# A change to a kernel

A Trainium2 kernel in raw Bass. Each change is traced through the code before it is run; then its result is given, and at the end why.

## The inputs

From the reference program:

~~~python
kernel_name = 'mk_xattn_ffn_d1_seqx_r4_71cc5c'
~~~

The reference program's inputs, by name, type and shape:

~~~text
x: float32 [4, 1024, 256]
ctx_768: float32 [4, 64, 192]
L0_xattn_Wq: float32 [256, 1024]
L0_xattn_Wk: float32 [192, 1024]
L0_xattn_Wv: float32 [192, 1024]
L0_xattn_Wo: float32 [1024, 256]
L0_xattn_bo: float32 [256]
L0_ffn_gate_w: float32 [8, 256]
L0_ffn_gate_b: float32 [8]
L0_ffn_w1: float32 [8, 256, 352]
L0_ffn_b1: float32 [8, 352]
L0_ffn_w3: float32 [8, 256, 352]
L0_ffn_b3: float32 [8, 352]
L0_ffn_w2: float32 [8, 352, 256]
L0_ffn_b2: float32 [8, 256]
L0_ffn_sw1: float32 [256, 352]
L0_ffn_sb1: float32 [352]
L0_ffn_sw3: float32 [256, 352]
L0_ffn_sb3: float32 [352]
L0_ffn_sw2: float32 [352, 256]
L0_ffn_sb2: float32 [256]
~~~

## The kernel

This version passes the check below. Parts that the changes do not touch are left out, as marked.

~~~python
from contextlib import ExitStack
import concourse.bass as bass
from concourse import mybir
F32 = mybir.dt.float32
F32R = mybir.dt.float32r
BF16 = mybir.dt.bfloat16
I32 = mybir.dt.int32
ALU = mybir.AluOpType
ACT = mybir.ActivationFunctionType
AX = mybir.AxisListType
P = 128
BANK = 512
PADS = P
LN_EPS = 1e-5
LOWEST = -3.0e38
def wait(eng, sem, n):
    if not isinstance(n, int) or n > 0:
        eng.wait_ge(sem, n)
def xattn_moe(nc, x, ctx, Wq, Wk, Wv, Wo, bo, gate_w, gate_b, w1, b1, w3, b3, w2, b2,
              sw1, sb1, sw3, sb3, sw2, sb2, out):
    B, N, D = x.shape
    _, NK, DC = ctx.shape
    INNER = Wq.shape[1]
# ... lines 24 to 30 stand in the diff
    TPB = N // P
    KD = D // P
# ... lines 33 to 39 left out
    KH = H3 // P
    HR = H - (KH - 1) * P
# ... lines 42 to 50 stand in the diff
            return on.enter_context(nc.sbuf_tensor(name, shape, dt))
        def sem(name):
            return stack.enter_context(nc.semaphore(name))
        ident = sb("ident", [P, P], F32)
        gateT = sb("gateT", [P, KD, E], F32)
        gateb_bc = sb("gateb_bc", [P, E], F32)
        minus_half = sb("minus_half", [P, 1], F32)
# ... lines 58 to 70 stand in the diff
        ws13 = sb("ws13", [P, KD, 2 * H], F32, raw)
# ... lines 72 to 79 left out
        pre = ExitStack()
        wq_sb = sb("wq_sb", [P, KD, INNER], F32, pre)
        wkh = sb("wkh", [P, 2, INNER], F32R, pre)
        raw = ExitStack()
# ... lines 84 to 104 left out
        pre = ExitStack()
        raw = ExitStack()
# ... lines 107 to 111 left out
        wvh = sb("wvh", [P, 2, INNER], F32R, pre)
# ... lines 113 to 120 stand in the diff
        pTh = sb("pTh", [P, 2, HK], F32R, att)
# ... lines 122 to 130 left out
        hsum = sb("hsum", [P, 2, HEADS], F32, att)
# ... lines 132 to 146 stand in the diff
        mB = sb("mB", [P, NT, E], F32, math)
# ... lines 148 to 150 left out
        slot8 = sb("slot8", [P, NT, E], F32, math)
# ... lines 152 to 167 stand in the diff
        pref = sb("pref", [P, E], F32)
# ... lines 169 to 175 stand in the diff
        def sems(name):
            return [sem(name + "_even"), sem(name + "_odd")]
        def before(t):
            return 16 * (t // 2)
# ... lines 180 to 192 left out
        pre_w_lo = sem("pre_w_lo")
# ... lines 194 to 201 stand in the diff
        sw_hi = sem("sw_hi")
        sw_lo = sem("sw_lo")
        x_in = sems("x_in")
        xres_in = sems("xres_in")
# ... lines 206 to 228 left out
        x2_out = sems("x2_out")
# ... lines 230 to 235 left out
        xn2_out = sems("xn2_out")
# ... lines 237 to 243 left out
        chosen_ok = sem("chosen_ok")
# ... lines 245 to 263 stand in the diff
        UV_ok = sem("UV_ok")
# ... lines 265 to 267 left out
        H_ok = sem("H_ok")
# ... lines 269 to 278 stand in the diff
            s0 = (lag + 2) // 2 * 2
            s1 = s0 + (n - lead - s0) // per * per
            for s in range(-lead if begun is None else begun, s0):
                body(s, s % 2)
            loop(eng, s0, s1, body, per)
            for s in range(s1, n + lag):
                body(s, s % 2)
        def loop(eng, start, end, body, per):
            if start == end:
# ... lines 288 to 324 stand in the diff
        plan = [("C", 0, 0), ("C", 0, 1), ("W", 0, 0), ("K", 0, 0)]
# ... lines 326 to 344 left out
        def _(sp):
            def tile_step(s, par):
                t = s + 3
                if has(t, NT):
                    wait(sp, xn_ok, t - 1)
                    sp.dma_start(xin[:, (par + 1) % 2, :], x_rows[bass.ts(t, P), :]).then_inc(x_in[(par + 1) % 2], 16)
                t = s - 5
                if has(t, NT):
                    wait(sp, xn2_ok, t + 1)
                    sp.dma_start(xn2_dram[bass.ts(t, P), :], xn2[:, (par + 1) % 2, :]).then_inc(xn2_out[(par + 1) % 2], 16)
                t = s - 4
                if has(t, NT):
                    wait(sp, x2_ok, t + 1)
                    sp.dma_start(x2_dram[bass.ts(t, P), :], x2[:, par, :]).then_inc(x2_out[par], 16)
                t = s - 2
                if has(t, NT):
                    wait(sp, x2_ok, t - 1)
                    sp.dma_start(xres[:, par, :], x_rows[bass.ts(t, P), :]).then_inc(xres_in[par], 16)
# ... lines 363 to 371 left out
            sp.dma_start(bo_bc[:, :], bo.rearrange("(a d) -> a d", a=1).to_broadcast([P, D])).then_inc(small_in, 16)
            sp.dma_start(gateb_bc[:, :], gate_b.rearrange("(a d) -> a d", a=1).to_broadcast([P, E])).then_inc(small_in, 16)
# ... lines 374 to 376 left out
            sp.dma_start(bs13[:, 0:H], sb1.rearrange("(a d) -> a d", a=1).to_broadcast([P, H])).then_inc(small_in, 16)
            sp.dma_start(bs13[:, H:2 * H], sb3.rearrange("(a d) -> a d", a=1).to_broadcast([P, H])).then_inc(small_in, 16)
            sp.dma_start(ws13[:, :, 0:H], sw1.rearrange("(k p) h -> p k h", p=P)).then_inc(sw_in, 16)
            sp.dma_start(ws13[:, :, H:2 * H], sw3.rearrange("(k p) h -> p k h", p=P)).then_inc(sw_in, 16)
            sp.wait_ge(raw2_zero, 1)
            sp.dma_start(ws2[:, 0:KH - 1, :], sw2[0:(KH - 1) * P, :].rearrange("(c p) d -> p c d", p=P)).then_inc(sw_in, 16)
            sp.dma_start(ws2[0:HR, KH - 1, :], sw2[(KH - 1) * P:H, :]).then_inc(sw_in, 16)
            sp.dma_start(ws2[HR:HR + 1, KH - 1, :], sb2.rearrange("(a d) -> a d", a=1)).then_inc(sw_in, 16)
            tile_step(-1, 1)
# ... lines 386 to 433 stand in the diff
            pool.wait_ge(id_ok, 1)
            pool.affine_select(out=ident[:, :], in_=ident[:, :], compare_op=ALU.not_equal, fill=1.0, base=0,
                               pattern=[[-1, P]], channel_multiplier=1).then_inc(id_ok, 1)
            pool.memset(ws2[:, KH - 1, :], 0.0).then_inc(raw2_zero, 1)
            pool.memset(zeros[:, :], 0.0).then_inc(zeros_ok, 1)
# ... lines 439 to 448 stand in the diff
                    p = (par + 1) % 2
                    wait(pool, mv1_ok, t + 1)
                    wait(pool, nm1_ok, t - 1)
                    wait(pool, xn_ok, t - 1)
                    pool.tensor_tensor(rs1[:, p, 0:1], mv1[:, p, 1:2], eps[:, :], ALU.add).then_inc(eps1_ok, 1)
                    wait(pool, eps1_ok, t + 1)
                    pool.tensor_tensor(rs1[:, p, 1:2], rs1[:, p, 0:1], minus_half[:, :], ALU.pow).then_inc(rstd1_ok, 1)
                t = s - 5
                if has(t, NT):
                    p = (par + 1) % 2
                    wait(pool, mv2_ok, t + 1)
                    wait(pool, nm2_ok, t - 1)
                    wait(pool, xn2_ok, t - 1)
                    pool.tensor_tensor(rs2[:, p, 0:1], mv2[:, p, 1:2], eps[:, :], ALU.add).then_inc(eps2_ok, 1)
                    wait(pool, eps2_ok, t + 1)
                    pool.tensor_tensor(rs2[:, p, 1:2], rs2[:, p, 0:1], minus_half[:, :], ALU.pow).then_inc(rstd2_ok, 1)
                t = s - 2
                if has(t, NT):
                    p = par
                    wait(pool, inv_ok, t + 1)
                    heads = prob[:, p, :].rearrange("p (h k) -> p h k", k=NK)
                    pool.tensor_tensor(heads, heads, hinv[:, p, :].unsqueeze(2).to_broadcast([P, HEADS, NK]),
                                       ALU.mult).then_inc(norm_ok, 1)
                t = s - 3
                if has(t, NT):
                    p = (par + 1) % 2
                    wait(pool, xres_in[p], before(t) + 16)
                    pool.tensor_tensor(xres[:, p, :], xres[:, p, :], bo_bc[:, :], ALU.add).then_inc(xb_ok, 1)
# ... lines 477 to 487 left out
            pool.memset(ones[:, :], 1.0).then_inc(const_ok, 1)
            pool.memset(tri[:, :], 1.0).then_inc(const_ok, 1)
            pool.memset(upto[:, :, :], 1.0).then_inc(const_ok, 1)
            pool.iota(pref[:, :], pattern=[[-1, E]], base=E, channel_multiplier=0, allow_small_or_imprecise_dtypes=True).then_inc(const_ok, 1)
            pool.iota(tile128[:, :], pattern=[[P, NT]], base=0, channel_multiplier=0, allow_small_or_imprecise_dtypes=True).then_inc(const_ok, 1)
            pool.iota(unit_no[:, :], pattern=[[1, NU]], base=0, channel_multiplier=0, allow_small_or_imprecise_dtypes=True).then_inc(const_ok, 1)
            pool.wait_ge(const_ok, 11)
            pool.affine_select(out=tri[:, :], in_=tri[:, :], compare_op=ALU.is_gt, fill=0.0, base=0,
                               pattern=[[1, P]], channel_multiplier=-1).then_inc(const_ok, 1)
            pool.affine_select(out=upto[:, :, :], in_=upto[:, :, :], compare_op=ALU.is_ge, fill=0.0, base=0,
                               pattern=[[1, E], [-1, E]], channel_multiplier=0).then_inc(const_ok, 1)
            steps(pool, NT, 1, 5, tile_step, begun=1, per=6)
            for half in xn2_out + x2_out:
                pool.wait_ge(half, before(NT))
# ... lines 502 to 560 stand in the diff
                t = s - 6
                if has(t, NT):
# ... lines 563 to 565 left out
                    act.activation(xn2T[:, p, :], ps[:, 0, 0:D], ACT.Copy).then_inc(xn2T_ok, 1)
                t = s - 5
                if has(t, NT):
# ... lines 569 to 571 left out
                    wait(act, xn2_out[p], before(t))
                    act.activation(xn2[:, p, :], x2[:, p, :], ACT.Identity, bias=nm2[:, p, :],
                                   scale=rs2[:, p, 1:2]).then_inc(xn2_ok, 1)
                t = s + 1
                if has(t, NT):
# ... lines 577 to 579 left out
                    act.activation(xn[:, p, :], xin[:, p, :], ACT.Identity, bias=nm1[:, p, :],
                                   scale=rs1[:, p, 1:2]).then_inc(xn_ok, 1)
# ... lines 582 to 610 left out
            def high(kind, j):
                if j < NJ:
                    for sem_in, n in {"K": ((wk_in, 32),), "V": ((wv_in, 32),), "O": ((wo_in, 16),)}[kind]:
                        act.wait_ge(sem_in, n)
                    for out_, in_ in zip(w_pieces(kind, j, "high"), w_pieces(kind, j, "raw")):
                        last = act.activation(out_, in_, ACT.Copy)
                    last.then_inc(pre_w_hi, 1)
# ... lines 618 to 652 left out
# ... lines 653 to 682 stand in the diff
                    wait(act, Y_ok, t)
# ... lines 684 to 702 stand in the diff
                return ap.rearrange("p (h k) -> p h k", k=NK)
            def tile_step(s, par):
                t = s - 2
                if has(t, NT):
                    p = par
                    wait(dve, exp_ok, t + 1)
                    dve.tensor_reduce(hsum[:, p, 0:HS], heads(prob[:, p, 0:HS * NK]), AX.X, ALU.add).then_inc(sum_ok, 1)
# ... lines 710 to 713 left out
                if has(t, NT):
# ... lines 715 to 717 left out
                    dve.scalar_tensor_tensor(out=nm2[:, p, :], in0=mv2[:, p, 0:1], scalar=-1.0, in1=rs2[:, p, 1:2],
                                             op0=ALU.mult, op1=ALU.mult).then_inc(nm2_ok, 1)
                t = s + 1
                if has(t, NT):
# ... lines 722 to 724 left out
                    dve.scalar_tensor_tensor(out=nm1[:, p, :], in0=mv1[:, p, 0:1], scalar=-1.0, in1=rs1[:, p, 1:2],
                                             op0=ALU.mult, op1=ALU.mult).then_inc(nm1_ok, 1)
# ... lines 727 to 816 left out
# ... lines 817 to 833 stand in the diff
                t = s - 3
                if has(t, NALL):
                    wait(dve, hTh_ok, t + 1)
                    wait(dve, Y_ok, t)
# ... lines 838 to 844 stand in the diff
                            dve.wait_ge(b13_in, 32 * E)
# ... lines 846 to 850 left out
                    dve.tensor_tensor(uv[:, :, :], ps[:, 1 + 2 * p:3 + 2 * p, 0:H], bias, ALU.add).then_inc(bias_ok, 1)
# ... lines 852 to 866 stand in the diff
                ins.then_inc(rt, 1)
                dve.wait_ge(rt, linked[0])
            def over_e(ap):
                return ap.unsqueeze(2).to_broadcast([P, NT, E])
            dve.wait_ge(lg_ok, NT)
            dve.wait_ge(O_ok, NT)
            dve.wait_ge(const_ok, 13)
            link(dve.tensor_reduce(v32[:, 0, :], logits[:, :, :], AX.X, ALU.max))
            dve.tensor_tensor(mA[:, :, :], logits[:, :, :], over_e(v32[:, 0, :]), ALU.subtract).then_inc(rt_sub, 1)
            dve.wait_ge(rt_exp, 1)
            link(dve.tensor_reduce(v32[:, 1, :], score[:, :, :], AX.X, ALU.add))
# ... lines 878 to 891 left out
            dve.tensor_tensor(chosen[:, :, :], first[:, :, :], second[:, :, :], ALU.add).then_inc(chosen_ok, 1)
# ... lines 893 to 900 stand in the diff
            ends = v32[:, 4, 2 * E:3 * E]
# ... lines 902 to 913 left out
            link(dve.scalar_tensor_tensor(out=slot8[:, :, :], in0=begin.unsqueeze(1).to_broadcast([P, NT, E]),
                                          scalar=float(P), in1=ps[:, 6, 0:NT * E].rearrange("p (t e) -> p t e", e=E),
                                          op0=ALU.mult, op1=ALU.add))
# ... lines 917 to 929 stand in the diff
            link(dve.tensor_reduce(passed, big[:, :, :], AX.X, ALU.add))
            link(dve.tensor_scalar(expert_of[:, :], passed, float(E - 1), None, ALU.min))
            link(dve.memset(step_experts[:, :], 0))
# ... lines 933 to 941 stand in the diff
# ... lines 942 to 984 left out
            def tile_step(s, par):
# ... lines 986 to 1037 left out
                if has(t, NT):
# ... lines 1039 to 1042 left out
                    for k in range(KD):
# ... lines 1044 to 1050 stand in the diff
                    return parts[part][:, bass.ds(e, 1), k, cols].rearrange("p a n -> p (a n)")
                e_uv = e_y = None
# ... lines 1053 to 1067 stand in the diff
                    else:
                        wait(pe, sum_row_ok, t - 1)
                    w2s = (w2h, w2l) if is_routed(t, routed) else (ws2h, ws2l)
                    product(ps[:, 6 + p, 0:D],
                            lambda k, part: (hTh, hTl)[part][:, k * P:(k + 1) * P],
# ... lines 1073 to 1090 stand in the diff
                        last = pe.transpose(ps[:, 5, k * P:(k + 1) * P], hid[:, p, k * P:(k + 1) * P], ident[:, :])
# ... lines 1092 to 1100 stand in the diff
                                       lambda k, part: (uxTh, uxTl)[part][:, p, k * P:(k + 1) * P],
                                       lambda k, part: weights(w13, e_uv, k, part, slice(g * H, (g + 1) * H)), KD)
# ... lines 1103 to 1109 stand in the diff
            pe.matmul(ps[:, 6, 0:NT * E], tri[:, :], flat, start=True, stop=False, skip_group_check=True)
            for t in range(NT - 1):
                n = NT - 1 - t
                last = pe.matmul(ps[:, 6, (t + 1) * E:NT * E], ones[:, :],
                                 chosen[:, t:t + 1, :].to_broadcast([P, n, E]), start=False, stop=(t == NT - 2),
# ... lines 1115 to 1121 stand in the diff
def kernel(**inputs):
# ... lines 1123 to 1137 left out
~~~

## The check

Each version is built for the chip and then run in the instruction-level simulator with its race detector on. The run must end, and the outputs must be finite and agree with the reference within bounds. A version can fail by a data race, a semaphore race, a deadlock, NaN or inf, wrong values, a read of memory that it has not written, or a refusal by the build. The simulator fills memory that was never written with NaN and refuses most reads of bytes that still belong to an earlier tile. The race detector takes semaphore waits and drains, with what follows from them, as order. Queue order serves between TensorE's matmuls and transposes, except in the row-tile case below; on another engine it does not order a compute instruction's write after an earlier compute instruction's read, whatever the distance. It also counts as data races, when nothing orders them, two engines on one PSUM bank and 32-partition quadrant, reads included; two matmuls from different row tiles of one tiling mode into one bank and quadrant; and two Pool instructions in which different Q7 cores both read or both write the same 16 partitions, the cores being counted from each operand's start partition. A wait on an engine's compute instruction covers its earlier compute instructions. Most reads of SBUF or PSUM bytes last written under another tensor's name are refused, padding included.

## Change 1, to the kernel above

~~~diff
--- before.py
+++ after.py
@@ -24,7 +24,10 @@
     DH = 64
     HEADS = INNER // DH
     E, _, H = w1.shape
-    E_DVE = E // 4
+    E_DVE = E // 2
+    DISP = 3
+    XR = 8
+    RW = D + 2
     TOP = 2
     T = B * N
     NT = T // P
@@ -42,9 +45,9 @@
     NU = TOP * NT + E - 1
     assert HK == 2 * BANK and BK == 2 * P and D == 2 * P and NK == 64 and HR < P
     x_rows = x.rearrange("b n d -> (b n) d")
-    xn2_dram = nc.dram_tensor("xn2_scratch", [T + PADS, D], F32, kind="Internal").ap()
+    xn2_dram = nc.dram_tensor("xn2_scratch", [T, D], F32, kind="Internal").ap()
     x2_dram = nc.dram_tensor("x2_scratch", [T, D], F32, kind="Internal").ap()
-    slots_dram = nc.dram_tensor("slots_scratch", [P * NU, 2], I32, kind="Internal").ap()
+    xd_dram = nc.dram_tensor("dispatch_scratch", [P * NU, RW], F32, kind="Internal").ap()
     stack = ExitStack()
     with stack:
         def sb(name, shape, dt, on=stack):
@@ -58,13 +61,14 @@
         eps = sb("eps", [P, 1], F32)
         record = sb("record", [P, NT, TOP, 2], I32)
         slot = sb("slot", [P, TOP, NT], I32)
-        slot_col = sb("slot_col", [P, TOP, NT], I32)
-        slot_row = sb("slot_row", [P, TOP, NT], I32)
         expert_of = sb("expert_of", [P, NU], I32)
         step_experts = sb("step_experts", [P, NU + 4], I32)
-        slots = sb("slots", [P, NU, 2], I32)
-        idx_in = sb("idx_in", [P, 2, 1], I32)
-        idx_out = sb("idx_out", [P, 2, 1], I32)
+        pre = ExitStack()
+        vTh = sb("vTh", [P, 2, B, 2, NK], F32R, pre)
+        vTl = sb("vTl", [P, 2, B, 2, NK], F32R, pre)
+        pre.close()
+        yrow = sb("yrow", [P, 4, D], F32)
+        xr = sb("xr", [P, XR, RW], F32)
         ws13h = sb("ws13h", [P, KD, 2 * H], F32R)
         ws2h = sb("ws2h", [P, KH, D], F32R)
         raw = ExitStack()
@@ -113,8 +117,6 @@
         woh = sb("woh", [P, NJ, D], F32R, pre)
         ctxTh = sb("ctxTh", [P, 2, BK], F32R, pre)
         ctxTl = sb("ctxTl", [P, 2, BK], F32R, pre)
-        vTh = sb("vTh", [P, 2, B, 2, NK], F32R, pre)
-        vTl = sb("vTl", [P, 2, B, 2, NK], F32R, pre)
         pre.close()
         xres = sb("xres", [P, 2, D], F32, att)
         prob = sb("prob", [P, 2, HK], F32, att)
@@ -132,15 +134,8 @@
         nmax = sb("nmax", [P, 2, HEADS - HS], F32, att)
         hinv = sb("hinv", [P, 2, HEADS], F32, att)
         att.close()
-        w13h = sb("w13h", [P, E, KD, 2 * H], F32R)
-        w2h = sb("w2h", [P, E, KH, D], F32R)
-        raw = ExitStack()
-        w2_raw = sb("w2_raw", [P, E, KH, D], F32, raw)
-        w13_raw = sb("w13_raw", [P, E, KD, 2 * H], F32, raw)
-        raw.close()
-        w2l = sb("w2l", [P, E, KH, D], F32R)
         math = ExitStack()
-        sb("below_math", [P, E * KD * 2 * H - 3072 - 512], F32, math)
+        sb("below_math", [P, (E - 2) * KD * 2 * H], F32, math)
         mA = sb("mA", [P, NT, E], F32, math)
         score = sb("score", [P, NT, E], F32, math)
         biased = sb("biased", [P, NT, E], F32, math)
@@ -152,16 +147,21 @@
         big = sb("big", [P, NU, E], F32, math)
         v32 = sb("v32", [P, 8, NT], F32, math)
         math.close()
+        w13h = sb("w13h", [P, E, KD, 2 * H], F32R)
+        w2h = sb("w2h", [P, E, KH, D], F32R)
+        raw = ExitStack()
+        w2_raw = sb("w2_raw", [P, E, KH, D], F32, raw)
+        w13_raw = sb("w13_raw", [P, E, KD, 2 * H], F32, raw)
+        raw.close()
+        w2l = sb("w2l", [P, E, KH, D], F32R)
         w13l = sb("w13l", [P, E, KD, 2 * H], F32R)
         b13 = sb("b13", [P, E, 2 * H], F32)
-        xrow = sb("xrow", [P, 2, D], F32)
-        x2row = sb("x2row", [P, 2, D], F32)
         uxTh = sb("uxTh", [P, 2, D], F32R)
         uxTl = sb("uxTl", [P, 2, D], F32R)
         hid = sb("hid", [P, 2, H3], F32)
         hTh = sb("hTh", [P, H3], F32R)
         hTl = sb("hTl", [P, H3], F32R)
-        yrow = sb("yrow", [P, 2, D], F32)
+        uv = sb("uv", [P, 2, H], F32)
         logits = sb("logits", [P, NT, E], F32)
         tri = sb("tri", [P, P], BF16)
         ones = sb("ones", [P, P], BF16)
@@ -169,7 +169,6 @@
         upto = sb("upto", [P, E, E], F32)
         tile128 = sb("tile128", [P, NT], F32)
         unit_no = sb("unit_no", [P, NU], F32)
-        uv = sb("uv", [P, 2, H], F32)
         ps = stack.enter_context(nc.psum_tensor("ps", [P, 8, BANK], F32))
         def f32(ap):
             return ap.bitcast(F32)
@@ -194,8 +193,9 @@
         hid_one = sem("hid_one")
         pad2_zero = sem("pad2_zero")
         const_ok = sem("const_ok")
-        table_out = sem("table_out")
+        pattern_ok = sem("pattern_ok")
         pads_out = sem("pads_out")
+        xd_init = sem("xd_init")
         pre_pe = sem("pre_pe")
         pre_act = sem("pre_act")
         pre_dve = sem("pre_dve")
@@ -245,19 +245,18 @@
         rank_ok = sem("rank_ok")
         slot_ok = sem("slot_ok")
         eid_ok = sem("eid_ok")
-        scat_out = sem("scat_out")
-        slots_in = sem("slots_in")
-        idx_in_ok = sem("idx_in_ok")
-        idx_out_ok = sem("idx_out_ok")
+        rec_ok = sem("rec_ok")
+        disp_in = [sem(f"disp_in{i}") for i in range(DISP)]
+        scat_out = [sem(f"scat_out{i}") for i in range(DISP)]
         waited_dve = sem("waited_dve")
         waited_pool = sem("waited_pool")
-        raw_in = [sem("raw_in_even"), sem("raw_in_odd")]
+        raw_in = [sem(f"raw_in{e}") for e in range(E)]
         w_hi = sem("w_hi")
         w_lo = sem("w_lo")
         w_lo_pool = sem("w_lo_pool")
         b13_in = sem("b13_in")
-        row_in = sems("row_in")
-        gather_in = sems("gather_in")
+        xs_in = sems("xs_in")
+        xr_in = [sem(f"xr_in{i}") for i in range(XR)]
         X_ok = sem("X_ok")
         uxTh_ok = sem("uxTh_ok")
         uxTl_ok = sem("uxTl_ok")
@@ -269,10 +268,10 @@
         hTh_ok = sem("hTh_ok")
         hTl_ok = sem("hTl_ok")
         Y_ok = sem("Y_ok")
-        x2row_in = sems("x2row_in")
+        x2_in = [sem(f"x2_in{i}") for i in range(4)]
         sum_row_ok = sem("sum_row_ok")
         y_ok = sem("y_ok")
-        sum_row_out = sems("sum_row_out")
+        sum_row_out = [sem(f"sum_row_out{i}") for i in range(4)]
         y_out = sems("y_out")
         NALL = NT + NU
         def steps(eng, n, lead, lag, body, begun=None, per=2):
@@ -288,37 +287,21 @@
                 return
             with eng.Fori(0, (end - start) // per) as k:
                 for i in range(per):
-                    body(per * k + (start + i), i % 2)
-        def weight_loop(eng, start, end, body, weight):
-            if start == end:
-                return
-            with eng.Fori(0, (end - start) // 4) as k:
-                for i in range(4):
-                    body(4 * k + (start + i), i % 2)
-                    if i % 2:
-                        weight(2 * k + i // 2, i // 2, k)
+                    body(per * k + (start + i), i % 2 if per < 8 else i)
         LAG = 4
-        LOOP_FROM = LAG + 2
-        def expert_steps(eng, body, begun=0, per=4, routed_per=6, weights=(0, 0), weight=None):
-            w0 = LOOP_FROM + weights[0]
-            w1 = w0 + 2 * weights[1]
-            s1 = w1 + (NT - w1) // per * per
-            r0 = NT + LAG + 2
-            r1 = r0 + (NALL - r0) // routed_per * routed_per
-            def shared(s, par):
-                body(s, par, False)
-            for s in range(begun, LOOP_FROM):
-                body(s, s % 2, None)
-            loop(eng, LOOP_FROM, w0, shared, per)
-            weight_loop(eng, w0, w1, shared, weight)
-            loop(eng, w1, s1, shared, per)
-            for s in range(s1, r0):
-                body(s, s % 2, None)
-            loop(eng, r0, r1, lambda s, par: body(s, par, True), routed_per)
+        W0 = 4
+        def unit_steps(eng, body, begun=0):
+            for s in range(begun, 8):
+                body(s, s % 8)
+            loop(eng, 8, NT - 8, lambda s, m: body(s, m, False), 8)
+            for s in range(NT - 8, NT + 8):
+                body(s, s % 8)
+            r1 = NT + 8 + (NU - 8) // 8 * 8
+            loop(eng, NT + 8, r1, lambda s, m: body(s, m, True), 8)
             for s in range(r1, NALL + LAG):
-                body(s, s % 2, True)
+                body(s, s % 8)
         def is_routed(t, routed):
-            return t >= NT if routed is None else routed
+            return t >= NT if isinstance(t, int) else routed
         def has(t, n):
             return not isinstance(t, int) or 0 <= t < n
         halves = [(slice(0, DH), 0), (slice(DH, P), 1)]
@@ -386,48 +369,58 @@
             sp.wait_ge(pre_pe, NPRE)
             sp.wait_ge(pre_dve, NPRE)
             steps(sp, NT, 3, 5, tile_step, begun=0, per=6)
+            def dispatch_rows(t):
+                m = t % DISP
+                wait(sp, scat_out[m], 32 * (t // DISP))
+                sp.dma_start(xr[:, 2 + 2 * m:4 + 2 * m, 0:D],
+                             xn2_dram[t * P:(t + 1) * P, :].unsqueeze(1).to_broadcast([P, TOP, D])).then_inc(disp_in[m], 16)
+            def dispatch_record(t):
+                m = t % DISP
+                sp.dma_start(xr[:, 2 + 2 * m:4 + 2 * m, D:RW], record[:, t, :, :].bitcast(F32)).then_inc(disp_in[m], 16)
             for half in xn2_out + x2_out:
                 sp.wait_ge(half, before(NT))
+            sp.wait_ge(xd_init, 128)
+            sp.wait_ge(pads_out, 16)
+            for t in range(DISP):
+                dispatch_rows(t)
             sp.wait_ge(O_ok, NT)
             sp.wait_ge(lg_ok, NT)
             sp.wait_ge(x2_ok, NT)
-            def shared_step(s, par):
-                t = s + 2
-                if has(t, NT):
-                    wait(sp, X_ok, t - 1)
-                    sp.dma_start(xrow[:, par, :], xn2_dram[bass.ts(t, P), :]).then_inc(row_in[par], 16)
-                t = s - 4
-                if has(t, NT):
-                    wait(sp, sum_row_ok, t + 1)
-                    sp.dma_start(out[bass.ts(t, P), :], yrow[:, par, :]).then_inc(sum_row_out[par], 16)
-                t = s - 2
-                if has(t, NT):
-                    wait(sp, sum_row_ok, t - 1)
-                    sp.dma_start(x2row[:, par, :], x2_dram[bass.ts(t, P), :]).then_inc(x2row_in[par], 16)
-            def weight(e, par, half):
-                sp.wait_ge(eid_ok, 1)
-                sp.wait_ge(pad2_zero, 1)
-                wait(sp, raw_in[par], 80 * half)
-                one = bass.ds(e, 1)
-                sp.dma_start(w13_raw[:, one, :, 0:H], w1[one, :, :].rearrange("e (k p) h -> p e k h", p=P)).then_inc(raw_in[par], 16)
-                sp.dma_start(w13_raw[:, one, :, H:2 * H], w3[one, :, :].rearrange("e (k p) h -> p e k h", p=P)).then_inc(raw_in[par], 16)
-                sp.dma_start(w2_raw[:, one, 0:KH - 1, :], w2[one, 0:(KH - 1) * P, :].rearrange("e (c p) d -> p e c d", p=P)).then_inc(raw_in[par], 16)
-                sp.dma_start(w2_raw[0:HR, one, KH - 1, :], w2[one, (KH - 1) * P:H, :].rearrange("e p d -> p e d")).then_inc(raw_in[par], 16)
-                sp.dma_start(w2_raw[HR:HR + 1, one, KH - 1, :], b2[one, :].rearrange("e (a d) -> a e d", a=1)).then_inc(raw_in[par], 16)
-                for i, b in enumerate((b1, b3)):
-                    sp.dma_start(b13[:, one, i * H:(i + 1) * H],
-                                 b[one, :].rearrange("(a e) h -> a e h", a=1).to_broadcast([P, 1, H])).then_inc(b13_in, 16)
-            lead = 2
-            for s in range(-lead, LOOP_FROM):
-                shared_step(s, s % 2)
-            w_end = LOOP_FROM + 2 * E
-            s1 = w_end + (NT - lead - w_end) // 4 * 4
-            weight_loop(sp, LOOP_FROM, w_end, shared_step, weight)
-            loop(sp, w_end, s1, shared_step, 4)
-            for s in range(s1, NT + LAG):
-                shared_step(s, s % 2)
-            sp.wait_ge(y_out[0], before(NU + 1))
-            sp.wait_ge(y_out[1], before(NU))
+            for e in range(E):
+                sp.dma_start(w13_raw[:, e, :, 0:H], w1[e, :, :].rearrange("(k p) h -> p k h", p=P)).then_inc(raw_in[e], 16)
+                sp.dma_start(w13_raw[:, e, :, H:2 * H], w3[e, :, :].rearrange("(k p) h -> p k h", p=P)).then_inc(raw_in[e], 16)
+                sp.dma_start(w2_raw[:, e, 0:KH - 1, :], w2[e, 0:(KH - 1) * P, :].rearrange("(c p) d -> p c d", p=P)).then_inc(raw_in[e], 16)
+                if e == 0:
+                    sp.wait_ge(pad2_zero, 1)
+                sp.dma_start(w2_raw[0:HR, e, KH - 1, :], w2[e, (KH - 1) * P:H, :]).then_inc(raw_in[e], 16)
+                sp.dma_start(w2_raw[HR:HR + 1, e, KH - 1, :], b2[e, :].rearrange("(a d) -> a d", a=1)).then_inc(raw_in[e], 16)
+            sp.wait_ge(rec_ok, 1)
+            for t in range(DISP):
+                dispatch_record(t)
+            for t in range(DISP, NT):
+                dispatch_rows(t)
+                dispatch_record(t)
+                if t % 2 and t // 2 - 1 < E:
+                    e = t // 2 - 1
+                    for i, b in enumerate((b1, b3)):
+                        sp.dma_start(b13[:, e, i * H:(i + 1) * H],
+                                     b[e, :].rearrange("(a h) -> a h", a=1).to_broadcast([P, H])).then_inc(b13_in, 16)
+            for m in range(DISP):
+                sp.wait_ge(scat_out[m], 32 * len(range(m, NT, DISP)))
+            def routed_load(u, m):
+                sp.dma_start(xr[:, m, :], xd_dram[bass.ts(u, P), :]).then_inc(xr_in[m], 16)
+            def routed_reload(v, m):
+                wait(sp, y_out[m % 2], 16 * (v // 2) + 16)
+                routed_load(v + XR, m)
+            for u in range(XR):
+                if u < 2:
+                    sp.wait_ge(X_ok, NT - 1 + u)
+                routed_load(u, u)
+            loop(sp, 0, NU // XR * XR - XR, routed_reload, XR)
+            for v in range(NU // XR * XR - XR, NU - XR):
+                routed_reload(v, v % XR)
+            sp.wait_ge(y_out[0], 16 * len(range(0, NU, 2)))
+            sp.wait_ge(y_out[1], 16 * len(range(1, NU, 2)))
         @block.gpsimd
         def _(pool):
             pool.memset(ident[:, :], 0.0).then_inc(id_ok, 1)
@@ -439,10 +432,10 @@
             pool.memset(minus_half[:, :], -0.5).then_inc(const_ok, 1)
             pool.memset(eps[:, :], LN_EPS).then_inc(const_ok, 1)
             pool.iota(record[:, :, :, 0], pattern=[[P, NT], [0, TOP]], base=0, channel_multiplier=1).then_inc(const_ok, 1)
-            pool.memset(slots[:, :, 1], 0).then_inc(const_ok, 1)
-            pool.iota(slots[:, :, 0], pattern=[[0, NU]], base=T, channel_multiplier=1).then_inc(const_ok, 1)
-            pool.wait_ge(const_ok, 5)
-            pool.dma_start(slots_dram.rearrange("(p n) c -> p n c", p=P), slots[:, :, :]).then_inc(table_out, 16)
+            pool.memset(xr[:, XR - 1, :], 0.0).then_inc(const_ok, 1)
+            pool.wait_ge(const_ok, 4)
+            pool.iota(xr[:, XR - 1, D:D + 1].bitcast(I32), pattern=[[0, 1]], base=T, channel_multiplier=1).then_inc(pattern_ok, 1)
+            pool.dma_start(out[T:T + PADS, :], xr[:, XR - 1, 0:D]).then_inc(pads_out, 16)
             def tile_step(s, par):
                 t = s + 1
                 if has(t, NT):
@@ -502,59 +495,46 @@
             pool.wait_ge(O_ok, NT)
             pool.wait_ge(lg_ok, NT)
             pool.memset(w2_raw[:, :, KH - 1, :], 0.0).then_inc(pad2_zero, 1)
-            pool.memset(yrow[:, 0, :], 0.0).then_inc(hid_one, 1)
             pool.memset(hid[:, :, H:H3], 0.0).then_inc(hid_one, 1)
-            pool.wait_ge(hid_one, 2)
+            pool.wait_ge(hid_one, 1)
             pool.memset(hid[:, :, H:H + 1], 1.0).then_inc(hid_one, 1)
-            pool.dma_start(xn2_dram[T:T + PADS, :], yrow[:, 0, :]).then_inc(pads_out, 16)
-            pool.dma_start(out[T:T + PADS, :], yrow[:, 0, :]).then_inc(pads_out, 16)
             pool.wait_ge(sw_hi, 1)
             pool.tensor_tensor(ws13l[:, :, :], ws13[:, :, :], f32(ws13h[:, :, :]), ALU.subtract).then_inc(sw_lo, 1)
             pool.wait_ge(sw_hi, 2)
             pool.tensor_tensor(ws2l[:, :, :], ws2[:, :, :], f32(ws2h[:, :, :]), ALU.subtract).then_inc(sw_lo, 1)
-            pool.wait_ge(table_out, 16)
+            pool.wait_ge(xd_init, 128)
             pool.wait_ge(slot_ok, 1)
             for t in range(NT):
+                m = t % DISP
+                pool.wait_ge(disp_in[m], 32 * (t // DISP + 1))
                 for k in range(TOP):
-                    pool.indirect_dma_start(slots_dram, bass.IndirectOffsetOnAxis(ap=slot[:, k, t:t + 1], axis=0),
-                                            record[:, t, k, :], None).then_inc(scat_out, 16)
-            pool.wait_ge(scat_out, 16 * TOP * NT)
-            pool.dma_start(slots[:, :, :], slots_dram.rearrange("(p n) c -> p n c", p=P)).then_inc(slots_in, 16)
-            with pool.Fori(E_DVE, E) as e:
-                one = bass.ds(e, 1)
-                wait(pool, w_hi, 3 * e + 3)
-                for k in range(KD):
-                    pool.tensor_tensor(w13l[:, one, k, :], w13_raw[:, one, k, :], f32(w13h[:, one, k, :]),
-                                       ALU.subtract).then_inc(w_lo_pool, 1)
-                flat = [a[:, one, :, :].rearrange("p e c d -> p (e c d)") for a in (w2l, w2_raw, w2h)]
-                pool.tensor_tensor(flat[0], flat[1], f32(flat[2]), ALU.subtract).then_inc(w_lo_pool, 1)
-            pool.wait_ge(pads_out, 32)
-            pool.wait_ge(slots_in, 16)
-            def routed_step(s, par):
-                t = s - 4
-                if has(t, NU):
-                    p = par
-                    if isinstance(t, int) and t == 0:
-                        for half in sum_row_out:
-                            pool.wait_ge(half, before(NT))
-                    wait(pool, y_out[1 - p], before(t + 1))
-                    pool.tensor_copy(idx_out[:, p, :], slots[:, bass.ds(t, 1), 0]).then_inc(idx_out_ok, 1)
-                    wait(pool, idx_out_ok, t + 1)
-                    wait(pool, y_ok, t + 1)
-                    pool.sem_inc(waited_pool, 1)
-                    pool.indirect_dma_start(out, bass.IndirectOffsetOnAxis(ap=idx_out[:, p, :], axis=0),
-                                            yrow[:, p, :], None, compute_op=ALU.add).then_inc(y_out[p], 16)
-                t = s + 2
-                if has(t, NU):
-                    p = par
-                    wait(pool, gather_in[p], before(t))
-                    pool.tensor_copy(idx_in[:, p, :], slots[:, bass.ds(t, 1), 0]).then_inc(idx_in_ok, 1)
-                    wait(pool, idx_in_ok, t + 1)
-                    wait(pool, X_ok, NT + t - 1)
-                    pool.sem_inc(waited_pool, 1)
-                    pool.indirect_dma_start(xrow[:, p, :], None, xn2_dram,
-                                            bass.IndirectOffsetOnAxis(ap=idx_in[:, p, :], axis=0)).then_inc(gather_in[p], 16)
-            steps(pool, NU, 2, 4, routed_step, per=6)
+                    pool.indirect_dma_start(xd_dram, bass.IndirectOffsetOnAxis(ap=slot[:, k, t:t + 1], axis=0),
+                                            xr[:, 2 + 2 * m + k, :], None).then_inc(scat_out[m], 16)
+            pool.sem_inc(w_lo_pool, E_DVE)
+            def low_piece(i):
+                e, k = E_DVE + i // 3, i % 3
+                wait(pool, w_hi, 3 * e + k + 1)
+                if k < KD:
+                    pool.tensor_tensor(w13l[:, e, k, :], w13_raw[:, e, k, :], f32(w13h[:, e, k, :]), ALU.subtract)
+                else:
+                    flat = [a[:, e, :, :].rearrange("p c d -> p (c d)") for a in (w2l, w2_raw, w2h)]
+                    pool.tensor_tensor(flat[0], flat[1], f32(flat[2]), ALU.subtract).then_inc(w_lo_pool, 1)
+            def routed_step(u, m):
+                wait(pool, y_ok, u + 1)
+                wait(pool, y_out[1 - m % 2], before(u + 1))
+                pool.sem_inc(waited_pool, 1)
+                pool.indirect_dma_start(out, bass.IndirectOffsetOnAxis(ap=xr[:, m, D:D + 1].bitcast(I32), axis=0),
+                                        yrow[:, m % 4, :], None, compute_op=ALU.add).then_inc(y_out[m % 2], 16)
+            pieces = 3 * (E - E_DVE)
+            low_piece(0)
+            u0 = 16
+            for u in range(u0):
+                routed_step(u, u % XR)
+                if u + 1 < pieces:
+                    low_piece(u + 1)
+            loop(pool, u0, NU // XR * XR, routed_step, XR)
+            for u in range(NU // XR * XR, NU):
+                routed_step(u, u % XR)
         @block.scalar
         def _(act):
             def tile_step(s, par):
@@ -653,30 +633,55 @@
             act.wait_ge(pre_pe, NPRE)
             act.wait_ge(pre_dve, NPRE)
             act.wait_ge(small_in, 96)
-            steps(act, NT, 1, 6, tile_step, begun=0, per=6)
+            def begin_step(s, par):
+                tile_step(s, par)
+                if isinstance(s, int) and s < 8:
+                    units = slice(9 * s, min(9 * s + 9, NU))
+                    n = units.stop - units.start
+                    act.dma_start(xd_dram.rearrange("(u p) c -> p u c", p=P)[:, units, :],
+                                  xr[:, XR - 1:XR, :].to_broadcast([P, n, RW])).then_inc(xd_init, 16)
+            act.wait_ge(pattern_ok, 1)
+            steps(act, NT, 1, 6, begin_step, begun=0, per=6)
+            def shared_load(t, m):
+                wait(act, X_ok, t - 1)
+                act.dma_start(xr[:, m % 2, 0:D], xn2_dram[bass.ts(t, P), :]).then_inc(xs_in[m % 2], 16)
+            for half in xn2_out + x2_out:
+                act.wait_ge(half, before(NT))
+            for t in range(2):
+                shared_load(t, t)
             act.wait_ge(rt_sub, 1)
             act.activation(score[:, :, :], mA[:, :, :], ACT.Exp).then_inc(rt_exp, 1)
             act.wait_ge(sw_in, 80)
             act.activation(ws13h[:, :, :], ws13[:, :, :], ACT.Copy).then_inc(sw_hi, 1)
             act.activation(ws2h[:, :, :], ws2[:, :, :], ACT.Copy).then_inc(sw_hi, 1)
-            def unit_step(s, par, routed):
+            def high(e):
+                act.wait_ge(raw_in[e], 80)
+                if e == E - 2:
+                    act.wait_ge(eid_ok, 1)
+                for k in range(KD):
+                    act.activation(w13h[:, e, k, :], w13_raw[:, e, k, :], ACT.Copy).then_inc(w_hi, 1)
+                flat = [a[:, e, :, :].rearrange("p c d -> p (c d)") for a in (w2h, w2_raw)]
+                act.activation(flat[0], flat[1], ACT.Copy).then_inc(w_hi, 1)
+            def unit_step(s, m, routed=None):
                 t = s - 4
                 if has(t, NALL) and is_routed(t, routed):
-                    p = par
-                    if isinstance(t, int) and t == NT:
-                        act.wait_ge(slots_in, 16)
-                    if isinstance(t, int) and t < NT + 2:
-                        act.wait_ge(sum_row_out[p], before(NT))
+                    u, y = t - NT, (m + 4) % 4
                     wait(act, Y_ok, t + 1)
-                    wait(act, y_out[p], before(t - NT))
-                    act.activation(yrow[:, p, :], ps[:, 6 + p, 0:D], ACT.Copy,
-                                   scale=slots[:, bass.ds(t - NT, 1), 1].bitcast(F32)).then_inc(y_ok, 1)
+                    if isinstance(u, int) and u < 4:
+                        act.wait_ge(sum_row_out[y], 16 * (NT // 4))
+                    else:
+                        wait(act, y_out[m % 2], 16 * (u // 2) - 16)
+                    act.activation(yrow[:, y, :], ps[:, 6 + m % 2, 0:D], ACT.Copy,
+                                   scale=xr[:, (m + 4) % XR, D + 1:RW]).then_inc(y_ok, 1)
                 t = s
                 if has(t, NALL):
-                    p = par
+                    p = m % 2
                     wait(act, X_ok, t + 1)
                     wait(act, UV_ok, t - 1)
                     act.activation(uxTh[:, p, :], ps[:, 0, 0:D], ACT.Copy).then_inc(uxTh_ok, 1)
+                t = s + 2
+                if t < NT if isinstance(t, int) else not routed:
+                    shared_load(t, m)
                 t = s - 3
                 if has(t, NALL):
                     wait(act, H_ok, t + 1)
@@ -684,19 +689,25 @@
                     act.activation(hTh[:, :], ps[:, 5, 0:H3], ACT.Copy).then_inc(hTh_ok, 1)
                 t = s - 2
                 if has(t, NALL):
-                    p = par
+                    p = m % 2
                     wait(act, z_ok, t + 1)
                     act.activation(hid[:, p, 0:H], hid[:, p, 0:H], ACT.Silu).then_inc(h_ok, 1)
-            def weight(e, par, half):
-                one = bass.ds(e, 1)
-                wait(act, raw_in[par], 80 * half + 80)
-                for k in range(KD):
-                    act.activation(w13h[:, one, k, :], w13_raw[:, one, k, :], ACT.Copy).then_inc(w_hi, 1)
-                high, raw = [a[:, one, :, :].rearrange("p e c d -> p (e c d)") for a in (w2h, w2_raw)]
-                act.activation(high, raw, ACT.Copy).then_inc(w_hi, 1)
+                t = s - 3
+                if has(t, NALL) and not is_routed(t, routed):
+                    y = (m + 1) % 4
+                    wait(act, sum_row_out[y], 16 * (t // 4))
+                    act.dma_start(yrow[:, y, :], x2_dram[bass.ts(t, P), :]).then_inc(x2_in[y], 16)
+                t = s - 5
+                if has(t, NALL) and not is_routed(t, routed):
+                    y = (m + 3) % 4
+                    wait(act, sum_row_ok, t + 1)
+                    act.dma_start(out[bass.ts(t, P), :], yrow[:, y, :]).then_inc(sum_row_out[y], 16)
+                if isinstance(s, int) and 4 <= s < 4 + E // 2:
+                    high(2 * (s - 4))
+                    high(2 * (s - 4) + 1)
             act.wait_ge(lg_ok, NT)
-            act.wait_ge(hid_one, 3)
-            expert_steps(act, unit_step, weights=(4, E), weight=weight)
+            act.wait_ge(hid_one, 2)
+            unit_steps(act, unit_step)
         @block.vector
         def _(dve):
             def heads(ap):
@@ -817,17 +828,16 @@
             dve.wait_ge(pre_pe, NPRE)
             dve.wait_ge(pre_act, NPRE)
             steps(dve, NT, 2, 6, tile_step, begun=0, per=6)
-            def unit_step(s, par, routed):
+            def unit_step(s, m, routed=None):
                 t = s - 4
                 if has(t, NALL) and not is_routed(t, routed):
-                    p = par
+                    p, y = m % 2, m % 4
                     wait(dve, Y_ok, t + 1)
-                    wait(dve, x2row_in[p], before(t) + 16)
-                    wait(dve, sum_row_out[p], before(t))
-                    dve.tensor_tensor(yrow[:, p, :], ps[:, 6 + p, 0:D], x2row[:, p, :], ALU.add).then_inc(sum_row_ok, 1)
+                    wait(dve, x2_in[y], 16 * (t // 4) + 16)
+                    dve.tensor_tensor(yrow[:, y, :], ps[:, 6 + p, 0:D], yrow[:, y, :], ALU.add).then_inc(sum_row_ok, 1)
                 t = s
                 if has(t, NALL):
-                    p = par
+                    p = m % 2
                     wait(dve, uxTh_ok, t + 1)
                     wait(dve, UV_ok, t - 1)
                     dve.tensor_tensor(uxTl[:, p, :], ps[:, 0, 0:D], f32(uxTh[:, p, :]), ALU.subtract).then_inc(uxTl_ok, 1)
@@ -838,7 +848,7 @@
                     dve.tensor_tensor(hTl[:, :], ps[:, 5, 0:H3], f32(hTh[:, :]), ALU.subtract).then_inc(hTl_ok, 1)
                 t = s - 1
                 if has(t, NALL):
-                    p = (par + 1) % 2
+                    p = (m + 1) % 2
                     if is_routed(t, routed):
                         e = dve.value_load(expert_of[0:1, bass.ds(t - NT, 1)], min_val=0, max_val=E - 1)
                         if isinstance(t, int) and t == NT:
@@ -852,15 +862,15 @@
                     wait(dve, bias_ok, t + 1)
                     wait(dve, H_ok, t - 1)
                     dve.tensor_tensor(hid[:, p, 0:H], uv[:, 0, :], uv[:, 1, :], ALU.mult).then_inc(z_ok, 1)
-            def weight(e, *_):
-                one = bass.ds(e, 1)
+                if isinstance(s, int) and 8 - E_DVE <= s < 8:
+                    low(s - 8 + E_DVE)
+            def low(e):
                 for k in range(KD):
                     wait(dve, w_hi, 3 * e + k + 1)
-                    dve.tensor_tensor(w13l[:, one, k, :], w13_raw[:, one, k, :], f32(w13h[:, one, k, :]),
-                                      ALU.subtract).then_inc(w_lo, 1)
+                    dve.tensor_tensor(w13l[:, e, k, :], w13_raw[:, e, k, :], f32(w13h[:, e, k, :]), ALU.subtract)
                 wait(dve, w_hi, 3 * e + 3)
-                low, raw, high = [a[:, one, :, :].rearrange("p e c d -> p (e c d)") for a in (w2l, w2_raw, w2h)]
-                dve.tensor_tensor(low, raw, f32(high), ALU.subtract).then_inc(w_lo, 1)
+                flat = [a[:, e, :, :].rearrange("p c d -> p (c d)") for a in (w2l, w2_raw, w2h)]
+                dve.tensor_tensor(flat[0], flat[1], f32(flat[2]), ALU.subtract).then_inc(w_lo, 1)
             linked = [0]
             def link(ins):
                 linked[0] += 1
@@ -893,8 +903,9 @@
             for k, mark in enumerate((first, second)):
                 link(dve.tensor_tensor(mA[:, :, :], mark[:, :, :], score[:, :, :], ALU.mult))
                 link(dve.tensor_reduce(record[:, :, k, 1].bitcast(F32), mA[:, :, :], AX.X, ALU.add))
+            dve.sem_inc(rec_ok, 1)
             dve.wait_ge(small_in, 96)
-            unit_step(0, 0, None)
+            unit_step(0, 0)
             dve.wait_ge(rank_ok, 1)
             rows = v32[:, 4, 0:E]
             tiles = v32[:, 4, E:2 * E]
@@ -917,13 +928,9 @@
             for k, mark in enumerate((first, second)):
                 link(dve.tensor_tensor(mA[:, :, :], mark[:, :, :], slot8[:, :, :], ALU.mult))
                 link(dve.tensor_reduce(v32[:, 5 + k, :], mA[:, :, :], AX.X, ALU.add))
-            link(dve.tensor_copy(slot[:, :, :], v32[:, 5:5 + TOP, :]))
-            link(dve.tensor_scalar(slot_col[:, :, :], slot[:, :, :], 7, None, ALU.logical_shift_right))
-            link(dve.tensor_scalar(slot_row[:, :, :], slot[:, :, :], P - 1, None, ALU.bitwise_and))
-            dve.scalar_tensor_tensor(out=slot[:, :, :], in0=slot_row[:, :, :], scalar=float(NU), in1=slot_col[:, :, :],
-                                     op0=ALU.mult, op1=ALU.add).then_inc(slot_ok, 1)
-            dve.wait_ge(hid_one, 3)
-            unit_step(1, 1, None)
+            dve.tensor_copy(slot[:, :, :], v32[:, 5:5 + TOP, :]).then_inc(slot_ok, 1)
+            dve.wait_ge(hid_one, 2)
+            unit_step(1, 1)
             link(dve.tensor_tensor(big[:, :, :], unit_no[:, :].unsqueeze(2).to_broadcast([P, NU, E]),
                                    ends.unsqueeze(1).to_broadcast([P, NU, E]), ALU.is_ge))
             passed = mB[:, :, :].rearrange("p t e -> p (t e)")[:, 0:NU]
@@ -933,9 +940,8 @@
             link(dve.tensor_copy(step_experts[:, 1:1 + NU], expert_of[:, :]))
             dve.scalar_tensor_tensor(out=step_experts[:, 4:4 + NU], in0=expert_of[:, :], scalar=float(E),
                                      in1=step_experts[:, 4:4 + NU], op0=ALU.mult, op1=ALU.add).then_inc(eid_ok, 1)
-            unit_step(2, 0, None)
-            dve.wait_ge(pads_out, 32)
-            expert_steps(dve, unit_step, begun=3, weights=(4, E_DVE), weight=weight)
+            unit_step(2, 2)
+            unit_steps(dve, unit_step, begun=3)
         @block.tensor
         def _(pe):
             PARTS = ((0, 0), (1, 0), (0, 1))
@@ -1044,7 +1050,7 @@
                         last = pe.transpose(ps[:, 0, k * P:(k + 1) * P], xn2[:, p, k * P:(k + 1) * P], ident[:, :])
                     last.then_inc(T2_ok, 1)
             steps(pe, NT, 0, 6, tile_step, per=6)
-            def unit_step(s, par, routed):
+            def unit_step(s, m, routed=None):
                 def weights(parts, e, k, part, cols):
                     if e is None:
                         return parts[part][:, k, cols]
@@ -1053,15 +1059,14 @@
                 if is_routed(s - 1, routed):
                     if isinstance(s, int) and s - 1 == NT:
                         pe.wait_ge(eid_ok, 1)
-                        pe.wait_ge(w_lo, 3 * E_DVE)
-                        pe.wait_ge(w_lo_pool, 3 * (E - E_DVE))
+                        pe.wait_ge(w_lo, E_DVE)
                     both = pe.value_load(step_experts[0:1, bass.ds(s - NT, 1)], min_val=0, max_val=E * E - 1)
                     e_uv = both % E
                     if is_routed(s - 4, routed):
                         e_y = both // E
                 t = s - 4
                 if has(t, NALL):
-                    p = par
+                    p = m % 2
                     wait(pe, hTl_ok, t + 1)
                     if is_routed(t - 2, routed):
                         wait(pe, y_ok, t - 1 - NT)
@@ -1073,18 +1078,19 @@
                             lambda k, part: weights(w2s, e_y, k, part, slice(0, D)), KH).then_inc(Y_ok, 1)
                 t = s
                 if has(t, NALL):
-                    p = par
                     if is_routed(t, routed):
-                        wait(pe, gather_in[p], before(t - NT) + 16)
+                        r = m % XR
+                        wait(pe, xr_in[r], 16 * ((t - NT) // XR) + 16)
                     else:
-                        wait(pe, row_in[p], before(t) + 16)
+                        r = m % 2
+                        wait(pe, xs_in[r], before(t) + 16)
                     wait(pe, uxTl_ok, t)
                     for k in range(KD):
-                        last = pe.transpose(ps[:, 0, k * P:(k + 1) * P], xrow[:, p, k * P:(k + 1) * P], ident[:, :])
+                        last = pe.transpose(ps[:, 0, k * P:(k + 1) * P], xr[:, r, k * P:(k + 1) * P], ident[:, :])
                     last.then_inc(X_ok, 1)
                 t = s - 3
                 if has(t, NALL):
-                    p = (par + 1) % 2
+                    p = (m + 1) % 2
                     wait(pe, h_ok, t + 1)
                     wait(pe, hTl_ok, t)
                     for k in range(KH):
@@ -1092,9 +1098,11 @@
                     last.then_inc(H_ok, 1)
                 t = s - 1
                 if has(t, NALL):
-                    p = (par + 1) % 2
+                    p = (m + 1) % 2
                     wait(pe, uxTl_ok, t + 1)
                     wait(pe, bias_ok, t - 1)
+                    if is_routed(t, routed):
+                        pe.wait_ge(w_lo_pool, e_uv + 1)
                     w13 = (w13h, w13l) if is_routed(t, routed) else (ws13h, ws13l)
                     for g in range(2):
                         last = product(ps[:, 1 + 2 * p + g, 0:H],
@@ -1103,7 +1111,7 @@
                     last.then_inc(UV_ok, 1)
             pe.wait_ge(x2_ok, NT)
             pe.wait_ge(lg_ok, NT)
-            unit_step(0, 0, None)
+            unit_step(0, 0)
             pe.wait_ge(chosen_ok, 1)
             flat = chosen[:, :, :].rearrange("p t e -> p (t e)")
             pe.matmul(ps[:, 7, 0:NT * E], ones[:, :], flat, start=True, stop=True).then_inc(rank_ok, 1)
@@ -1115,7 +1123,7 @@
                                  skip_group_check=True)
             last.then_inc(rank_ok, 1)
             pe.wait_ge(sw_lo, 2)
-            expert_steps(pe, unit_step, begun=1)
+            unit_steps(pe, unit_step, begun=1)
 _INS = ['x', 'ctx_768', 'L0_xattn_Wq', 'L0_xattn_Wk', 'L0_xattn_Wv', 'L0_xattn_Wo', 'L0_xattn_bo',
         'L0_ffn_gate_w', 'L0_ffn_gate_b', 'L0_ffn_w1', 'L0_ffn_b1', 'L0_ffn_w3', 'L0_ffn_b3', 'L0_ffn_w2', 'L0_ffn_b2',
         'L0_ffn_sw1', 'L0_ffn_sb1', 'L0_ffn_sw3', 'L0_ffn_sb3', 'L0_ffn_sw2', 'L0_ffn_sb2']
~~~

### Trace

1. The diff in order.
- Constants: `E_DVE` becomes E // 2; `DISP`, `XR`, `RW` are new. DRAM: `xn2_scratch` loses its pad rows, and `dispatch_scratch` [P*NU, RW] replaces `slots_scratch`.
- SBUF: `slots`, `idx_in`, `idx_out`, `slot_col`, `slot_row`, `xrow`, `x2row` go; `xr` [P, 8, RW] and a four-slot `yrow` come; `vTh`/`vTl` move under them; the math tiles move under `w13h`; `uv` moves.
- Semaphores: `table_out`, `slots_in`, `idx_*_ok`, `row_in`, `gather_in`, `x2row_in` go; `pattern_ok`, `xd_init`, `rec_ok`, `disp_in`, `xs_in`, `xr_in`, `x2_in` come; `raw_in`, `scat_out`, `sum_row_out` become lists.
- Loops: `unit_steps`, period 8, replaces `expert_steps`.
- SP: dispatch loads, all expert weight loads, routed loads with reloads.
- Pool: the constant section loses two `slots` instructions and gains a memset and an iota on `xr`; then scatters of whole rows, low pieces, scatter-adds.
- ACT: initialises the dispatch table, loads shared rows, rounds weights. DVE: residual taken in `yrow`, slot numbers plain. PE: reads `xr`, waits on `w_lo_pool`.

2. Layout. `pre` holds `vTh`, `vTl`, closes, and `yrow`, `xr` take the same bytes. From the asserts BK = 2P and NK = 64, so B = 4, and each v tile is 2*4*2*64 = 1024 words. `yrow` is 4*256 = 1024 words and covers `vTh`. `vTl` covers words 0 to 1023 of `xr`. Does the early memset of `xr[:, XR-1, :]` hit `vTl`? Slot 7 starts at 7*258 = 1806, beyond 1023. No collision. The whole space sum cannot be formed, since many allocations are left out.

3. Dispatch-table initialisation. Pool writes slot 7 by memset, then `pool.wait_ge(const_ok, 4)`, then the iota with `.then_inc(pattern_ok, 1)`. Increments of `const_ok` before that wait: `minus_half` 1, `eps` 2, `record` 3, the `xr` memset 4. The wait is met exactly. ACT waits `pattern_ok` 1 and issues eight DMAs of 16 each, giving the 128 that SP and Pool wait for. SP waits `xd_init` 128 and `pads_out` 16 before it overwrites slot 7 as a dispatch slot (m = 2, k = 1). The reuse is ordered.

4. What became of the rest of the `const_ok` counts? The old section gave five: `minus_half`, `eps`, `record`, `slots` memset, `slots` iota, with the wait at 5. The unchanged lines then give six more: `ones`, `tri`, `upto`, `pref`, `tile128`, `unit_no`. That makes 11, and `pool.wait_ge(const_ok, 11)` follows. Two `affine_select`s raise it to 13, the number in `dve.wait_ge(const_ok, 13)`.
New section: two `slots` increments removed, one on the `xr` memset added, and the second new instruction counts on `pattern_ok`. So 4 + 6 = 10 before the wait for 11. The total after the selects would be 12, against DVE's 13.

5. Can an increment in the omitted Pool lines 477 to 487 make up the missing one? Suppose one stood there. In the old kernel 12 would precede the wait, and the second `affine_select`, on `upto`, would be number 14. `dve.wait_ge(const_ok, 13)` would then be met by the select on `tri`, leaving the `upto` mask uncovered by DVE's wait for the constants. Both printed old constants, 11 and 13, and the old wait at 5, match the printed increments with none hidden. The printed lines therefore leave the count at 10, and no later instruction of another printed block increments `const_ok`.

6. Consequence by hand. Pool issues the six constant instructions, `const_ok` reaches 10, and Pool stops at the wait for 11. The only printed later increments are the two selects behind that same wait. Pool never reaches `steps(pool, NT, 1, 5, tile_step, begun=1, per=6)`. That loop gives `rstd1_ok`, `norm_ok`, `xb_ok` and `rstd2_ok`. The normalised probabilities and residuals of the attention tiles are produced there, so `x2_ok` and `O_ok` cannot reach NT, and SP stays at its waits on `x2_out`. DVE's wait for 13 could not be met either.

7. Does something else fail earlier? Before the hang, the new accesses reached are the slot-7 memset, iota, `pads_out` DMA and possibly some initialisation DMAs. The DMA to `out` reads columns 0:D after the `const_ok` 4 wait, while the iota writes column D only; these bytes are disjoint. The memset value is the last write under the name `xr`. Slices of 9 units with NU at most 72 cover the table. Operands: iota on Pool in SBUF is allowed, and a broadcast DMA source may repeat by the Trainium skill's DMA page. No earlier fault appears.

8. Later places, briefly. `w_lo_pool`: Pool adds `E_DVE`, then one per expert, and PE waits `e_uv + 1`; expert `E_DVE`+j is met after its third piece. Pieces sit behind `routed_step`, piece 3j+2 needing `y_ok` 3j+2. At the UV of unit u, PE has issued Y through unit u-3, so `y_ok` can reach u-2. The first unit of that expert must be at least 3j+4, which depends on the routing; with evenly spread tokens it holds.

9. Math tiles over `w13h[E-2:]`: does ACT's `high(0)` at s = 4 overwrite a spill into `w2h`? ACT at s = 4 has waited `X_ok` 5. PE's fifth transpose waits `uxTl_ok` 4, which needs DVE's `unit_step(3)`, issued after `eid_ok`. The DVE math is complete by then, whatever the exact end of the math tiles.

10. Dispatch slots: `dispatch_rows(t)` waits `scat_out[m]` 32*(t // 3), and two scatters give 32 per trip; t = 3 waits 32, t = 6 waits 64. Pool waits `disp_in[m]` 32*(t // 3 + 1), matched by one row load and one record load. This closes.

11. Weighing. The routing-dependent cycle of step 8 is only possible; the missing increment of step 4 is met on every schedule, on Pool's own queue, before the main loop. The forecast is a hang at `pool.wait_ge(const_ok, 11)` with the count at 10. The one reservation is the omitted Pool lines, which the old constants argue against.

Verdict before the run: it deadlocks (chance of passing: 6 in 100).

### Result

The version deadlocked.

~~~text
DeadlockException: Deadlock detected!
simulate(): machine quiescent with 31 timeline(s) still parked — deadlock:
  core 0 I-1839: parked on SemWait { wait: SyncWait { sync_type: semaphore, id: 133, ant_name: Some("nm1_ok"), wait_mode: sem_ge_imm, wait_value: Some(3), wait_reg: None }, receive_overhead_ns: 4 }
  core 0 I-3622: parked on SemWait { wait: SyncWait { sync_type: semaphore, id: 132, ant_name: Some("rstd1_ok"), wait_mode: sem_ge_imm, wait_value: Some(3), wait_reg: None }, receive_overhead_ns: 11 }
  core 0 I-6322: parked on SemWait { wait: SyncWait { sync_type: semaphore, id: 137, ant_name: Some("xTl_ok"), wait_mode: sem_ge_imm, wait_value: Some(2), wait_reg: None }, receive_overhead_ns: 29 }
  core 0 I-789: parked on SemWait { wait: SyncWait { sync_type: semaphore, id: 116, ant_name: Some("const_ok"), wait_mode: sem_ge_imm, wait_value: Some(11), wait_reg: None }, receive_overhead_ns: 35 }
~~~

## Why change 1 failed

Another version passed the same check. Against the failing version (the hunks that bear on the fault; 8 others are left out):

~~~diff
--- before.py
+++ after.py
@@ -484,7 +485,7 @@
             pool.iota(pref[:, :], pattern=[[-1, E]], base=E, channel_multiplier=0, allow_small_or_imprecise_dtypes=True).then_inc(const_ok, 1)
             pool.iota(tile128[:, :], pattern=[[P, NT]], base=0, channel_multiplier=0, allow_small_or_imprecise_dtypes=True).then_inc(const_ok, 1)
             pool.iota(unit_no[:, :], pattern=[[1, NU]], base=0, channel_multiplier=0, allow_small_or_imprecise_dtypes=True).then_inc(const_ok, 1)
-            pool.wait_ge(const_ok, 11)
+            pool.wait_ge(const_ok, 10)
             pool.affine_select(out=tri[:, :], in_=tri[:, :], compare_op=ALU.is_gt, fill=0.0, base=0,
                                pattern=[[1, P]], channel_multiplier=-1).then_inc(const_ok, 1)
             pool.affine_select(out=upto[:, :, :], in_=upto[:, :, :], compare_op=ALU.is_ge, fill=0.0, base=0,
@@ -880,7 +878,7 @@
                 return ap.unsqueeze(2).to_broadcast([P, NT, E])
             dve.wait_ge(lg_ok, NT)
             dve.wait_ge(O_ok, NT)
-            dve.wait_ge(const_ok, 13)
+            dve.wait_ge(const_ok, 12)
             link(dve.tensor_reduce(v32[:, 0, :], logits[:, :, :], AX.X, ALU.max))
             dve.tensor_tensor(mA[:, :, :], logits[:, :, :], over_e(v32[:, 0, :]), ALU.subtract).then_inc(rt_sub, 1)
             dve.wait_ge(rt_exp, 1)
~~~

The rule comes from the code: a `wait_ge` needs increments that add up to its constant (on `const_ok` each adds 1), and Pool runs its queue in order.

Before the change, five increments preceded `pool.wait_ge(const_ok, 5)` and six more preceded `pool.wait_ge(const_ok, 11)`. The change drops the two `slots` instructions that counted on `const_ok` and adds one, `pool.memset(xr[:, XR - 1, :], 0.0)`. The new iota counts on `pattern_ok`. So 4 + 6 = 10 increments come before the unchanged wait for 11, and the only printed later ones, the two `affine_select`s, stand behind it. Pool parks there: the message lists `const_ok` with wait value 11 at I-789.

Pool therefore never enters `steps(pool, NT, 1, 5, tile_step, begun=1, per=6)`. The parked waits for `rstd1_ok` 3 and `nm1_ok` 3 fit two tiles done in the left-out lines before it; `xTl_ok` 2 is likely another consequence.

The repair that removes it is `pool.wait_ge(const_ok, 10)`. With the two selects the total is 12, so `dve.wait_ge(const_ok, 12)` must follow, or DVE would park at 13. Together they cure it, since 10 and 12 are reached, and each wait still covers every constant printed before it. In the earlier kernel the two removed increments made up the 11 and the 13.

A chip would hang too (not run): the Trainium skill's page on debugging hangs names unsatisfiable semaphore waits as a cause.

The trace in hindsight. Steps 4 to 6 decided it: 4 + 6 = 10 against 11, on every schedule. Step 1 has a small slip that changes nothing: `raw_in` and `sum_row_out` were already lists of two semaphores and only grow; of the three, only `scat_out` becomes a list.

Step 6 has one false detail: "SP stays at its waits on `x2_out`". SP parks earlier, inside `steps(sp, NT, 3, 5, ...)`: at s = 1, t = 4 it waits `xn_ok` 3, while only two tiles get `rstd1_ok`.

Step 5 rested on left-out lines; the parked wait and the passing version's 10 and 12 settle it. Step 8's "with evenly spread tokens it holds" is a guess, not run. Its arithmetic recounts correctly (unit at least 3j+4); the hunks printed above do not show whether the passing version keeps that cycle.

To carry over. When an edit removes, adds or moves instructions that increment a shared counting semaphore, recount every later constant waited on it, on the same engine and on others; here both 11 and 13 had to drop by one.
